# Attention pipeline: rescheduling of the output transpose, output projection and residual across PE, ACT and DVE, with new waits for the shared PSUM bank B

A Trainium2 kernel in raw Bass, reviewed for correctness before it was run.

## The reference

~~~python
import numpy as np
import jax
import jax.numpy as jnp
def _softmax(x, axis=-1):
    return jax.nn.softmax(x, axis=axis)
def _gelu(x):
    return jax.nn.gelu(x, approximate=True)
def _silu(x):
    return jax.nn.silu(x)
def _sigmoid(x):
    return jax.nn.sigmoid(x)
def _layernorm(x, axis=-1, eps=1e-05):
    m = jnp.mean(x, axis=axis, keepdims=True)
    v = jnp.var(x, axis=axis, keepdims=True)
    return (x - m) / jnp.sqrt(v + eps)
def _scatter_add(tgt, idx, src, axis=0):
    return tgt.at[idx].add(src)
def _segment_sum(src, seg, n):
    return jax.ops.segment_sum(src, seg, n)
kernel_name = 'mk_metaformer_d1_conv_nhwc256_r2_303303'
def setup_inputs(seed: int=0):
    np.random.seed(seed)
    _w = jnp.asarray
    def _rec_inputs():
        import jax
        import jax.numpy as jnp
        _gk = jax.random.key(seed)
        x = 7.22e-05 + 1 * jax.random.normal(jax.random.fold_in(_gk, 1), (1, 64, 128, 128), jnp.float32)
        return x
    x = _rec_inputs()
    def _L0_conv_setup():
        import jax, jax.numpy as jnp
        import numpy as np
        C_Z, H_Z, W_Z, NH, C = (64, 128, 128, 4, 32)
        EPS = 1e-05
        key = jax.random.key(seed)
        ks = jax.random.split(key, 8)
        s = 0.02
        return {'pair_rep': jax.random.normal(ks[0], (1, C_Z, H_Z, W_Z), jnp.float32), 'ln_w': jnp.ones((C_Z, H_Z, W_Z), jnp.float32), 'ln_b': jnp.zeros((C_Z, H_Z, W_Z), jnp.float32), 'wq': jax.random.normal(ks[1], (NH * C, C_Z), jnp.float32) * s, 'wk': jax.random.normal(ks[2], (NH * C, C_Z), jnp.float32) * s, 'wv': jax.random.normal(ks[3], (NH * C, C_Z), jnp.float32) * s, 'wb': jax.random.normal(ks[4], (NH, C_Z), jnp.float32) * s, 'wg_w': jax.random.normal(ks[5], (NH * C, C_Z), jnp.float32) * s, 'wg_b': jnp.zeros((NH * C,), jnp.float32), 'wrep_w': jax.random.normal(ks[6], (C_Z, NH * C), jnp.float32) * s, 'wrep_b': jnp.zeros((C_Z,), jnp.float32)}
    _L0_conv_all = _L0_conv_setup()
    _L0_conv_in = {k: v for k, v in _L0_conv_all.items() if k in ('ln_w', 'ln_b', 'wq', 'wk', 'wv', 'wb', 'wg_w', 'wg_b', 'wrep_w', 'wrep_b')}
    del _L0_conv_all
    def _L0_ffn_setup():
        import jax, jax.numpy as jnp
        import numpy as np
        TOP_K = 2
        key = jax.random.key(seed)
        ks = jax.random.split(key, 4)
        B, L, D, H, E = (8, 2048, 128, 512, 8)
        s = 0.02
        return {'x': jax.random.normal(ks[0], (B, L, D), jnp.float32), 'Wg': jax.random.normal(ks[1], (D, E), jnp.float32) * s, 'bg': jnp.zeros((E,), jnp.float32), 'W1': jax.random.normal(ks[2], (E, D, H), jnp.float32) * s, 'b1': jnp.zeros((E, H), jnp.float32), 'W2': jax.random.normal(ks[3], (E, H, D), jnp.float32) * s, 'b2': jnp.zeros((E, D), jnp.float32)}
    _L0_ffn_all = _L0_ffn_setup()
    _L0_ffn_in = {k: v for k, v in _L0_ffn_all.items() if k in ('Wg', 'bg', 'W1', 'b1', 'W2', 'b2')}
    del _L0_ffn_all
    return {'x': x, 'L0_conv_ln_w': _L0_conv_in['ln_w'], 'L0_conv_ln_b': _L0_conv_in['ln_b'], 'L0_conv_wq': _L0_conv_in['wq'], 'L0_conv_wk': _L0_conv_in['wk'], 'L0_conv_wv': _L0_conv_in['wv'], 'L0_conv_wb': _L0_conv_in['wb'], 'L0_conv_wg_w': _L0_conv_in['wg_w'], 'L0_conv_wg_b': _L0_conv_in['wg_b'], 'L0_conv_wrep_w': _L0_conv_in['wrep_w'], 'L0_conv_wrep_b': _L0_conv_in['wrep_b'], 'L0_ffn_Wg': _L0_ffn_in['Wg'], 'L0_ffn_bg': _L0_ffn_in['bg'], 'L0_ffn_W1': _L0_ffn_in['W1'], 'L0_ffn_b1': _L0_ffn_in['b1'], 'L0_ffn_W2': _L0_ffn_in['W2'], 'L0_ffn_b2': _L0_ffn_in['b2']}
def reference(x, L0_conv_ln_w, L0_conv_ln_b, L0_conv_wq, L0_conv_wk, L0_conv_wv, L0_conv_wb, L0_conv_wg_w, L0_conv_wg_b, L0_conv_wrep_w, L0_conv_wrep_b, L0_ffn_Wg, L0_ffn_bg, L0_ffn_W1, L0_ffn_b1, L0_ffn_W2, L0_ffn_b2):
    import jax
    import jax.numpy as jnp
    def _L0_conv_ref(pair_rep, ln_w, ln_b, wq, wk, wv, wb, wg_w, wg_b, wrep_w, wrep_b):
        import jax, jax.numpy as jnp
        import numpy as np
        C_Z, H_Z, W_Z, NH, C = (64, 128, 128, 4, 32)
        EPS = 1e-05
        B = pair_rep.shape[0]
        mu = jnp.mean(pair_rep, axis=(1, 2, 3), keepdims=True)
        var = jnp.var(pair_rep, axis=(1, 2, 3), keepdims=True)
        x = (pair_rep - mu) * jax.lax.rsqrt(var + EPS) * ln_w + ln_b
        def proj(w):
            y = jnp.einsum('oc,bcij->boij', w, x)
            return y.reshape(B, NH, C, H_Z, W_Z)
        q = proj(wq)
        k = proj(wk)
        v = proj(wv)
        g = jax.nn.sigmoid(proj(wg_w) + wg_b.reshape(1, NH, C, 1, 1))
        bias = jnp.einsum('hc,bcij->bhij', wb, x)
        scale = 1.0 / jnp.sqrt(jnp.float32(C))
        scores = jnp.einsum('bhcij,bhcik->bhijk', q, k) * scale + bias[:, :, None, :, :]
        a = jax.nn.softmax(scores, axis=-1)
        o = g * jnp.einsum('bhijk,bhcik->bhcij', a, v)
        o = o.transpose(0, 2, 1, 3, 4).reshape(B, C * NH, H_Z, W_Z)
        return jnp.einsum('oc,bcij->boij', wrep_w, o) + wrep_b.reshape(1, C_Z, 1, 1)
    def _L0_ffn_ref(x, Wg, bg, W1, b1, W2, b2):
        import jax, jax.numpy as jnp
        import numpy as np
        TOP_K = 2
        B, L, D = x.shape
        E = W1.shape[0]
        xf = x.reshape(-1, D)
        gate_logits = xf @ Wg + bg
        top_w, top_i = jax.lax.top_k(gate_logits, TOP_K)
        top_w = jax.nn.softmax(top_w, axis=-1)
        w_dense = jnp.sum(jax.nn.one_hot(top_i, E, dtype=xf.dtype) * top_w[..., None], axis=1)
        out = jnp.zeros_like(xf)
        for e in range(E):
            h = jax.nn.gelu(xf @ W1[e] + b1[e], approximate=False)
            out = out + w_dense[:, e:e + 1] * (h @ W2[e] + b2[e])
        return out.reshape(B, L, D)
    def _gn(v, G=32, eps=1e-05):
        B_, H_, W_, C_ = v.shape
        g = v.reshape(B_, H_, W_, G, C_ // G)
        m = jnp.mean(g, axis=(1, 2, 4), keepdims=True)
        s = jnp.var(g, axis=(1, 2, 4), keepdims=True)
        return ((g - m) / jnp.sqrt(s + eps)).reshape(v.shape)
    def _ln_c(v, eps=1e-06):
        m = jnp.mean(v, axis=-1, keepdims=True)
        s = jnp.var(v, axis=-1, keepdims=True)
        return (v - m) / jnp.sqrt(s + eps)
    def _ln_t(v, eps=1e-05):
        m = jnp.mean(v, axis=-1, keepdims=True)
        s = jnp.var(v, axis=-1, keepdims=True)
        return (v - m) / jnp.sqrt(s + eps)
    def _to_tokens(v):
        B_, H_, W_, C_ = v.shape
        return v.reshape(B_, H_ * W_, C_)
    def _from_tokens(t, like):
        return t.reshape(like.shape)
    x = x + _L0_conv_ref(_ln_c(x), L0_conv_ln_w, L0_conv_ln_b, L0_conv_wq, L0_conv_wk, L0_conv_wv, L0_conv_wb, L0_conv_wg_w, L0_conv_wg_b, L0_conv_wrep_w, L0_conv_wrep_b)
    t = _to_tokens(x)
    t = t + _L0_ffn_ref(_ln_t(t), L0_ffn_Wg, L0_ffn_bg, L0_ffn_W1, L0_ffn_b1, L0_ffn_W2, L0_ffn_b2)
    x = _from_tokens(t, x)
    return x
_drawn_inputs = setup_inputs
def setup_inputs(seed=0):
    import zlib
    import numpy as np
    out = dict(_drawn_inputs(seed))
    spreads = {'L0_conv_ln_w': (1.0, 0.6),
     'L0_conv_ln_b': (0.0, 0.8),
     'L0_conv_wg_b': (0.0, 0.8),
     'L0_conv_wrep_b': (0.0, 0.1),
     'L0_ffn_bg': (0.0, 0.268),
     'L0_ffn_b1': (0.0, 0.473),
     'L0_ffn_b2': (0.0, 0.1)}
    factors = {'L0_conv_wq': 8.0,
     'L0_conv_wk': 8.0,
     'L0_conv_wv': 8.0,
     'L0_conv_wb': 8.0,
     'L0_conv_wg_w': 8.0,
     'L0_conv_wrep_w': 8.0,
     'L0_ffn_W1': 2.858}
    for name, (base, spread) in spreads.items():
        noise = np.random.default_rng([zlib.crc32(name.encode()), seed]).standard_normal(out[name].shape)
        drawn = base * np.exp(spread * noise) if base else spread * noise
        out[name] = jnp.asarray(drawn.astype(out[name].dtype))
    for name, factor in factors.items():
        out[name] = (out[name] * factor).astype(out[name].dtype)
    return out
~~~

## The kernel before

This version passed the check below.

Parts that the change does not touch are left out, as marked.

~~~python
from contextlib import ExitStack
import concourse.bass as bass
from concourse import mybir
P = 128
F32 = mybir.dt.float32
F32R = mybir.dt.float32r
F16 = mybir.dt.float16
I32 = mybir.dt.int32
ALU = mybir.AluOpType
ACT = mybir.ActivationFunctionType
AX_X = mybir.AxisListType.X
RSQRT_SEED = float(0x5F3759DF)
BIG = 3.0e38
class Chain:
    def __init__(self, engine, sem):
        self.engine, self.sem, self.count = engine, sem, 0
    def link(self, instruction):
        self.count += 1
        instruction.then_inc(self.sem, 1)
        self.engine.wait_ge(self.sem, self.count)
def wait(engine, sem, value):
    if isinstance(value, int) and value <= 0:
# ... lines 23 to 32 left out
def build(nc, x, ln_w, ln_b, wq, wk, wv, wb, wg_w, wg_b, wrep_w, wrep_b, Wg, bg, W1, b1, W2, b2, out):
    _, C, H, W = x.shape
    NH = wb.shape[0]
    HC = wq.shape[0]
    D = HC // NH
    HALF = H // 2
    R = 4
    UNITS = H // R
    NQ = R * W
    ROWSTATS = 6
    CH = 4
    CR = HALF // CH
    E, _, HID = W1.shape
    HB = HID // P
    TOKENS = C * H
    TILE = 256
    SLOT_TILES = TOKENS // TILE + E - 1
    TILES = 2 * SLOT_TILES
    ROW = W + 4
    IN_BUFS = 8
    YO_BUFS = 4
    B2_ROWS = 33
    WPIECE = E * HID // UNITS
    assert W == P and H == P and 2 * C == P and HC == P and UNITS % 2 == 0
    with ExitStack() as ctx:
        def sb(name, shape, dt=F32):
            return ctx.enter_context(nc.sbuf_tensor(name, shape, dt))
        def psum(name, shape=(P, 512), dt=F32):
            return ctx.enter_context(nc.psum_tensor(name, list(shape), dt))
        def sem(name):
            return ctx.enter_context(nc.semaphore(name))
# ... lines 64 to 122 left out
        def sba(name, shape, dt=F32):
            return attention_memory.enter_context(nc.sbuf_tensor(name, shape, dt))
# ... lines 125 to 139 left out
        L = [sba(f"L{p}", [P, NH, R, P]) for p in range(2)]
# ... lines 141 to 155 left out
        def sbm(name, shape, dt=F32):
            return ctx.enter_context(nc.sbuf_tensor(name, shape, dt))
# ... lines 158 to 185 left out
        routed = [nc.dram_tensor(f"routed{k}", [SLOT_TILES * TILE, ROW], F32, kind="Internal").ap() for k in range(2)]
        expert_out = [nc.dram_tensor(f"expert_out{k}", [TOKENS + SLOT_TILES * TILE, W], F32, kind="Internal").ap() for k in range(2)]
        S = [psum(f"S{h}") for h in range(NH)]
        PT = [psum(f"PT{i}") for i in range(2)]
        A = psum("A")
        B = psum("B")
        AB = [A, B]
# ... lines 193 to 223 left out
        vg_low = sem("vg_low")
        norm_done = sem("norm_done")
        og_part = sem("og_part")
        res_done = sem("res_done")
        logits_ready = sem("logits_ready")
        exp_done = sem("exp_done")
# ... lines 230 to 235 left out
        ogt_full = sem("ogt_full")
        ogt_ready = sem("ogt_ready")
        oproj_done = sem("oproj_done")
        ffn_in = sem("ffn_in")
        small_in = sem("small_in")
        wsq_ready = sem("wsq_ready")
        b1_summing = sem("b1_summing")
        b1_summed = sem("b1_summed")
        dve_step2 = sem("dve_step2")
        wsq_summed = sem("wsq_summed")
        hscale_ready = sem("hscale_ready")
        w_high = sem("w_high")
        w_split = sem("w_split")
        bgate_spread = sem("bgate_spread")
        blanked = sem("blanked")
        xn_ready = sem("xn_ready")
        rows_scaled = sem("rows_scaled")
        xn_pooled = sem("xn_pooled")
        stage_T = sem("stage_T")
        xnT_ready = sem("xnT_ready")
        lg_full = sem("lg_full")
        gap_ready = sem("gap_ready")
        gate_exp = sem("gate_exp")
        totals_ready = sem("totals_ready")
        totals_summed = sem("totals_summed")
        meta_ready = sem("meta_ready")
        scattered = [sem(f"scattered{k}") for k in range(2)]
        table_ready = sem("table_ready")
        rows_loaded = [sem(f"rows_loaded{b}") for b in range(IN_BUFS)]
        fxT_full = sem("fxT_full")
        fx_high = sem("fx_high")
        fx_ready = sem("fx_ready")
        h_full = sem("h_full")
        gelu_done = sem("gelu_done")
        hh_ready = sem("hh_ready")
        hl_ready = sem("hl_ready")
        y_full = sem("y_full")
        y_ready = sem("y_ready")
        y_sent = [sem(f"y_sent{b}") for b in range(YO_BUFS)]
        y0_in = sem("y0_in")
        y0_added = sem("y0_added")
        y_in = [sem(f"y_in{c}") for c in range(CH)]
        y_added = sem("y_added")
        stored = sem("stored")
        xv = x[0].rearrange("c (f i) j -> f c i j", f=2)
        lwv = ln_w.rearrange("c (f i) j -> f c i j", f=2)
        lbv = ln_b.rearrange("c (f i) j -> f c i j", f=2)
        outv = out[0].rearrange("c (f i) j -> f c i j", f=2)
        LEAD = 8
        def chunk(c):
            return slice(c * CR, (c + 1) * CR)
        block = ctx.enter_context(nc.Block())
        FIRST = 6
        LAST = UNITS + 3
        def attention_steps(step, engine):
            for s in range(FIRST):
                step(s, s % 2)
            with engine.Fori(FIRST // 2, UNITS // 2) as g:
                step(2 * g, 0)
                step(2 * g + 1, 1)
            for s in range(UNITS, LAST):
                step(s, s % 2)
        def unit(s, p, delay, operation, *args):
            u = s - delay
            if not isinstance(u, int) or 0 <= u < UNITS:
                operation(u, (p + delay) % 2, *args)
        def rows(u, p):
            if isinstance(u, int):
                return slice((u // 2) * R, (u // 2) * R + R)
            g0 = (u - p) * (R // 2)
            return bass.ds(g0, R)
        BODY = 8
        LOOPS = (5, 45, 77)
        def tile_steps(engine, step, extra=None):
            assert LOOPS[2] == TILES - 1 and all((b - a) % BODY == 0 for a, b in zip(LOOPS, LOOPS[1:]))
            e = None
            for s in range(-1, LOOPS[0]):
                e = step(s, s % BODY, e)
            for n in range(2):
                with engine.Fori(0, (LOOPS[n + 1] - LOOPS[n]) // BODY) as g:
                    e = None
                    for k in range(BODY):
                        e = step(BODY * g + LOOPS[n] + k, (LOOPS[n] + k) % BODY, e)
                        if n == 1 and extra and k % 2:
                            extra(g, k // 2)
            e = None
            for s in range(LOOPS[2], TILES + 2):
                e = step(s, s % BODY, e)
        def tile_stages(s):
            if not isinstance(s, int):
                return True, True, True, True
            return s + 1 < TILES, 0 <= s < TILES, 1 <= s <= TILES, s >= 2
        def tile_at(t):
            return slice(t, t + 1) if isinstance(t, int) else bass.ds(t, 1)
        def sent_count(b, t):
            return 32 * ((t - b) // YO_BUFS + 1) if t >= b else 0
        def expert_of(engine, table, t, step):
            return engine.value_load(table[0:1, tile_at(t)], min_val=0, max_val=(E - 1) * step)
        GROUPS = HALF // R
        def pool_rows(g):
            return 1 + g % 2
# ... lines 337 to 358 left out
        def _(sp):
# ... lines 360 to 401 left out
            def sent_through(t):
                for b in range(YO_BUFS):
                    wait(sp, y_sent[b], sent_count(b, t))
            def load_rows(t):
                slot, n = divmod(t, SLOT_TILES)
                wait(sp, y_sent[t % YO_BUFS], sent_count(t % YO_BUFS, t - IN_BUFS))
                sp.dma_start(rows_in[t % IN_BUFS], routed_v[slot][n]).then_inc(rows_loaded[t % IN_BUFS], 16)
            LATER = SLOT_TILES + IN_BUFS
# ... lines 410 to 435 left out
        def _(pool):
# ... lines 437 to 464 left out
            def copy_x1(u, p):
                if p == 0:
                    wait(pool, xs_ready, u)
                    nc.gpsimd.tensor_copy(xf[:].rearrange("p (r w) -> p r w", w=W), x1[:, rows(u, 0), :]).then_inc(xf_ready, 1)
            def low_x(u, p):
                hi = slice(p * C, (p + 1) * C)
                lo = slice((1 - p) * C, (2 - p) * C)
                pool.wait_ge(xs_high, u + 1)
                wait(pool, og_ready, 2 * (u - 2))
                nc.gpsimd.tensor_tensor(xs[p][lo], xf[hi], xs[p][hi], ALU.subtract).then_inc(xs_ready, 1)
            def gate(u, p, half):
                pool.wait_ge(norm_done, 2 * u + half + 1)
                if half == 0:
                    wait(pool, ogt_full, u - 1)
                    pool.wait_ge(xs_ready, min(u + 3, UNITS) if isinstance(u, int) else u + 3)
                k = slice(2 * half, 2 * half + 2)
                nc.gpsimd.tensor_tensor(og[p][:, k, :], gt[p][:, k, :], on[half][:], ALU.mult).then_inc(og_part, 1)
# ... lines 482 to 515 left out
            for t in range(SLOT_TILES):
                for i in range(due[t - 1] if t else 0, min(HALF, due[t])):
                    scatter_rows(1, i)
                send_rows(t)
# ... lines 520 to 522 left out
        def _(act):
# ... lines 524 to 542 left out
            for c in range(CH):
                act.wait_ge(x1_ready, c + 1)
                for k in range(2 if c < CH // 2 else 0):
                    last = nc.scalar.activation(square_junk.rearrange("p (r w) -> p r w", w=W),
                                                x1[:, c * CR + k * CR // 2:c * CR + (k + 1) * CR // 2, :],
                                                ACT.Square, accum_out=xsq[:, 2 * c + k:2 * c + k + 1])
                    if c == CH // 2 - 1 and k == 1:
                        last.then_inc(squares_ready, 1)
                    else:
                        chain.link(last)
                for n in range(c * (CR // R), (c + 1) * (CR // R)):
                    act.wait_ge(bias_done, n + 1)
                    nc.scalar.activation(bias_rows[:, n * NQ:(n + 1) * NQ], S[n % 4][0:2 * NH, :], ACT.Copy).then_inc(bias_copied, 1)
            def high_x(u, p):
                act.wait_ge(xf_ready, (u - p) // 2 + 1)
                wait(act, vg_full, 2 * (u - 1))
                hi = slice(p * C, (p + 1) * C)
                nc.scalar.activation(xs[p][hi], xf[hi], ACT.Copy).then_inc(xs_high, 1)
            def copy_qk(u, p, n):
                act.wait_ge(qk_full, 2 * u + n + 1)
                if n == 0:
                    wait(act, s_full, 2 * (u - 1))
                nc.scalar.activation(qk[n][p][:], A[:], ACT.Copy).then_inc(qk_ready, 1)
            def gate_and_high_v(u, p, half):
                act.wait_ge(vg_full, 2 * u + half + 1)
                wait(act, og_ready, 2 * (u - 2) + half + 1)
                av = A[:].rearrange("p (r s c) -> p r s c", r=2, s=2)
                nc.scalar.activation(gt[p][:, 2 * half:2 * half + 2, :], av[:, :, 1, :], ACT.Tanh, scale=0.5)
                nc.scalar.activation(vh[p][:, 2 * half:2 * half + 2, :, 0:D],
                                     av[:, :, 0, :].rearrange("p r (h d) -> p r h d", d=D), ACT.Copy).then_inc(vg_high, 1)
            def high_p(u, p, i):
                act.wait_ge(pt_full, 4 * u + i + 1)
                wait(act, pv_done, 4 * u + i - 1)
                nc.scalar.activation(ph[i % 2][:], PT[i % 2][:], ACT.Copy).then_inc(ph_ready, 1)
            def exponentials(u, p, h):
                act.wait_ge(logits_ready, 4 * u + h + 1)
                for i in range(R):
                    last = nc.scalar.activation(L[p][:, h, i, :], L[p][:, h, i, :], ACT.Exp, scale=-1.0,
                                                bias=lmin[p][:, h * R + i:h * R + i + 1])
                last.then_inc(exp_done, 1)
            def copy_og(u, p):
                act.wait_ge(ogt_full, u + 1)
                wait(act, oproj_done, u)
                nc.scalar.activation(ogT[:], B[:], ACT.Copy).then_inc(ogt_ready, 1)
            def step(s, p):
                unit(s, p, 2, exponentials, 3)
                unit(s, p, 1, gate_and_high_v, 0)
                unit(s, p, 2, high_p, 0)
                unit(s, p, 0, high_x)
                unit(s, p, 2, high_p, 1)
                unit(s, p, 1, gate_and_high_v, 1)
                unit(s, p, 3, copy_og)
                unit(s, p, 1, exponentials, 0)
                unit(s, p, 0, copy_qk, 0)
                unit(s, p, 1, exponentials, 1)
                unit(s, p, 0, copy_qk, 1)
                unit(s, p, 2, high_p, 2)
                unit(s, p, 2, high_p, 3)
                unit(s, p, 1, exponentials, 2)
            attention_steps(step, act)
            for g in range(GROUPS):
                act.wait_ge(stage_T, g + 1)
                wait(act, lg_full, g - 1)
                nc.scalar.activation(xnT[g % 2], PT[g % 2][:], ACT.Copy).then_inc(xnT_ready, 1)
            act.wait_ge(gap_ready, 1)
            nc.scalar.activation(gate_e[:], key[:], ACT.Exp).then_inc(gate_exp, 1)
            act.wait_ge(ffn_in, 32)
            act.wait_ge(res_done, UNITS)
            for n in range(2):
                raw = w_raw[n][:].rearrange("p a r w -> p (a r w)")
                last = nc.scalar.activation(w_h[n][:].rearrange("p e b d -> p (e b d)"), raw, ACT.Square,
                                            accum_out=wsq[:, n:n + 1])
                if n == 0:
                    chain.link(last)
                else:
                    last.then_inc(wsq_ready, 1)
            act.wait_ge(hscale_ready, 1)
            for n in range(2):
                nc.scalar.activation(w_h[n][:].rearrange("p e b d -> p (e b d)"), w_raw[n][:].rearrange("p a r w -> p (a r w)"),
                                     ACT.Copy, scale=hscale[:, n:n + 1]).then_inc(w_high, 1)
            def tile_step(s, m, _=None):
                tokens, first, second, weighting = tile_stages(s)
                q = m % 2
                if tokens:
                    t, p = s + 1, 1 - q
                    act.wait_ge(fxT_full, t + 1)
                    nc.scalar.activation(fx_h[p][:], AB[p][:, 0:TILE], ACT.Copy).then_inc(fx_high, 1)
                if first:
                    t, p = s, q
                    e = expert_of(act, b1_at, s, HB)
                    for pair in range(2):
                        act.wait_ge(h_full, 2 * t + pair + 1)
                        for k in range(2):
                            b = 2 * pair + k
                            last = nc.scalar.activation(hf[p][:, b, :], S[2 * p + pair][:, k * TILE:(k + 1) * TILE], ACT.Gelu,
                                                        scale=inv_hscale[:, 0:1], bias=b1_flat[:, bass.ds(e + b, 1)])
                        last.then_inc(gelu_done, 1)
                if weighting:
                    t, p, b = s - 2, q, (m - 2) % YO_BUFS
                    wait(act, y_sent[b], sent_count(b, t - YO_BUFS) if isinstance(t, int) else (t - b) * (32 // YO_BUFS))
                    act.wait_ge(y_full, t + 1)
                    for k in range(2):
                        last = nc.scalar.activation(yo[b][:, k, :], PT[p][:, k * P:(k + 1) * P], ACT.Copy,
                                                    scale=rows_in[(m - 2) % IN_BUFS][:, k, W:W + 1])
                    last.then_inc(y_ready, 1)
            act.wait_ge(table_ready, 2)
# ... lines 649 to 651 left out
        def _(dve):
            chain = Chain(dve, dve_step)
            for c in range(CH):
                loaded = range(c, c + 1) if c < CH - 2 else range(c, CH) if c == CH - 2 else range(0)
                for n in loaded:
                    dve.wait_ge(x_in[n], 32)
# ... lines 658 to 707 left out
                k = slice(f * C, (f + 1) * C)
                last = nc.vector.tensor_tensor(w4l[k, f], w4[k], w4h[k], ALU.subtract)
            chain.link(last)
            dve.wait_ge(wrep_transposed, 1)
            for f in range(2):
                last = nc.vector.tensor_scalar(wrepT[:, f * C:(f + 1) * C], PT[1][:, 0:C], inv_scales[:, 2:3], 0.5, ALU.mult, ALU.mult)
            chain.link(last)
            nc.vector.tensor_copy(turn[0][:], scales[:, 0:1]).then_inc(weights_ready, 1)
            def low_v(u, p, half):
                dve.wait_ge(vg_high, 2 * u + half + 1)
                av = A[:].rearrange("p (r s c) -> p r s c", r=2, s=2)
                nc.vector.tensor_tensor(vl[p][:, 2 * half:2 * half + 2, :, 0:D],
                                        av[:, :, 0, :].rearrange("p r (h d) -> p r h d", d=D),
                                        vh[p][:, 2 * half:2 * half + 2, :, 0:D], ALU.subtract).then_inc(vg_low, 1)
            def low_p(u, p, i):
                dve.wait_ge(ph_ready, 4 * u + i + 1)
                nc.vector.tensor_tensor(pl[i % 2][:], PT[i % 2][:], ph[i % 2][:], ALU.subtract).then_inc(pl_ready, 1)
            def logits(u, p, h):
                if h % 2 == 0:
                    dve.wait_ge(s_full, 2 * u + h // 2 + 1)
                    if h == 0:
                        wait(dve, pt_full, 4 * (u - 1))
                    if h == 0 and isinstance(u, int) and u == 0:
                        dve.wait_ge(bias_in, 2 * 2 * NH * 16)
                        chain.link(nc.vector.tensor_scalar(biasN[:], biasN[:], bias_scale[:, 0:1], None, ALU.mult))
                    nc.vector.memset(turn[h // 2][:], 0.0)
                for i in range(R):
                    last = nc.vector.tensor_tensor_reduce(
                        out=L[p][:, h, i, :], in0=S[h][:, i * P:(i + 1) * P], in1=biasN[:, h, :],
                        scale=logit_scale[:, 0:1], scalar=BIG, op0=ALU.add, op1=ALU.min,
                        accum_out=lmin[p][:, h * R + i:h * R + i + 1])
                last.then_inc(logits_ready, 1)
            def normalise(u, p, half):
                dve.wait_ge(pv_done, 4 * u + 2 * half + 2)
                ov = B[:, 0:2 * NH * (D + 1)].rearrange("p (r h d) -> p r h d", r=2, h=NH)
                wait(dve, og_ready, 2 * u + half - 1)
                nc.vector.reciprocal(rden[half][:], ov[:, :, :, D]).then_inc(rden_ready, 1)
                dve.wait_ge(rden_ready, 2 * u + half + 1)
                nc.vector.tensor_tensor(on[half][:].rearrange("p r (h d) -> p r h d", d=D), ov[:, :, :, 0:D],
                                        rden[half][:].unsqueeze(3).broadcast_to([P, 2, NH, D]), ALU.mult).then_inc(norm_done, 1)
            def residual(u, p):
                dve.wait_ge(oproj_done, u + 1)
                k = slice(p * C, (p + 1) * C)
                dst = xt[k, rows(u, p), :].rearrange("p r w -> p (r w)")
                nc.vector.scalar_tensor_tensor(dst, B[k, :], brep[k, 0:1], dst, ALU.add, ALU.add).then_inc(res_done, 1)
            def step(s, p):
                unit(s, p, 1, logits, 1)
                unit(s, p, 2, low_p, 0)
                unit(s, p, 2, low_p, 1)
                unit(s, p, 1, low_v, 1)
                unit(s, p, 1, logits, 2)
                unit(s, p, 3, residual)
                unit(s, p, 1, logits, 3)
                unit(s, p, 2, normalise, 0)
                unit(s, p, 2, low_p, 2)
                unit(s, p, 2, low_p, 3)
                unit(s, p, 0, logits, 0)
                unit(s, p, 2, normalise, 1)
                unit(s, p, 0, low_v, 0)
            def step_and_statistics(s, p):
                step(s, p)
                if isinstance(s, int) and UNITS <= s <= UNITS + 1:
                    complete = (s - 3 + 1) // 2 * R
                    dve.wait_ge(res_done, s - 2)
                    row_statistics(24 * (s - UNITS), min(24 * (s - UNITS + 1), complete))
            attention_steps(step_and_statistics, dve)
            row_statistics(48, HALF - R)
            dve.wait_ge(res_done, UNITS)
            chain.count = 0
            chain.sem = dve_step2
            chain.link(nc.vector.memset(pay[:, :, W + 2:ROW], 0.0))
            chain.link(row_statistics(HALF - R, HALF))
            row_scales(chain, slice(0, HALF), 1e-5)
            nc.vector.tensor_copy(gtmp[:, 0:1], rstd[:, 0:1]).then_inc(rows_scaled, 1)
            for g in range(GROUPS):
                for i in range(g * R, (g + 1) * R - pool_rows(g)):
                    last = nc.vector.tensor_scalar(pay[:, i, 0:W], xt[:, i, :], mean[:, i:i + 1], rstd[:, i:i + 1],
                                                   ALU.subtract, ALU.mult)
                last.then_inc(xn_ready, 1)
            dve.wait_ge(bgate_spread, 1)
            chain.link(nc.vector.tensor_copy(bgate_all[:], B[:, E:2 * E]))
            dve.wait_ge(lg_full, GROUPS)
            dve.wait_ge(const_ready, 1)
            rows_e = [P, HALF, E]
            spread = lambda v: v.unsqueeze(2).broadcast_to(rows_e)
            chain.link(nc.vector.tensor_tensor(lg[:], S[2][:].rearrange("p (i e) -> p i e", e=E),
                                                bgate_all[:].unsqueeze(1).broadcast_to(rows_e), ALU.add))
            for k in range(2):
                chain.link(nc.vector.tensor_reduce(top[k][:], lg[:], AX_X, ALU.max))
                chain.link(nc.vector.tensor_tensor(r_a[:], lg[:], spread(top[k][:]), ALU.is_equal))
                chain.link(nc.vector.tensor_tensor(r_b[:], r_a[:], order8[:].unsqueeze(1).broadcast_to(rows_e), ALU.mult))
                chain.link(nc.vector.tensor_reduce(key[:], r_b[:], AX_X, ALU.max))
                chain.link(nc.vector.tensor_tensor(oh[k][:], r_b[:], spread(key[:]), ALU.is_equal))
                if k == 0:
                    chain.link(nc.vector.scalar_tensor_tensor(lg[:], oh[0][:], -BIG, lg[:], ALU.mult, ALU.add))
            nc.vector.tensor_tensor(key[:], top[1][:], top[0][:], ALU.subtract).then_inc(gap_ready, 1)
            def route(k):
                src, dst, other = oh[k], r_b, picked
                step_rows = 1
                while step_rows < HALF:
                    nc.vector.tensor_copy(dst[:, 0:step_rows, :], src[:, 0:step_rows, :])
                    chain.link(nc.vector.tensor_tensor(dst[:, step_rows:, :], src[:, step_rows:, :], src[:, 0:HALF - step_rows, :], ALU.add))
                    src, dst, other = dst, other, dst
                    step_rows *= 2
                assert src is picked
                nc.vector.tensor_tensor(r_b[:], picked[:], oh[k][:], ALU.subtract).then_inc(totals_ready, 1)
                dve.wait_ge(totals_ready, k + 1)
                dve.wait_ge(totals_summed, 2 * k + 2)
                chain.link(nc.vector.tensor_copy(counts[:], B[:, 0:2 * E]))
                tf, tg, th = tiles_f
                chain.link(nc.vector.tensor_scalar(tiles_i[:], counts[:, E:2 * E], float(TILE - 1), None, ALU.add))
# ... lines 819 to 821 left out
                for d in (1, 2, 4):
                    nc.vector.tensor_copy(b[:, 0:d], a[:, 0:d])
                    chain.link(nc.vector.tensor_tensor(b[:, d:], a[:, d:], a[:, 0:E - d], ALU.add))
                    a, b = b, (th if a is tf else a)
                inclusive = a
                chain.link(nc.vector.tensor_tensor(first_row[:], inclusive[:], tf[:], ALU.subtract))
# ... lines 828 to 907 left out
        def _(pe):
# ... lines 909 to 918 left out
            for n in range(HALF // R):
                if n % (CR // R) == 0:
                    pe.wait_ge(x1_ready, n // (CR // R) + 1)
                if n == HALF // R - 3:
                    pe.wait_ge(sums_ready, 1)
                    nc.tensor.matmul(B[:, 0:4], ones[:], sums[:, 0:4], start=True, stop=True).then_inc(squares_summed, 1)
                wait(pe, bias_copied, n - 3)
                nc.tensor.matmul(S[n % 4][0:2 * NH, :], wb_sb[:], x1[:, n * R:(n + 1) * R, :].rearrange("p r w -> p (r w)"),
                                 start=True, stop=True).then_inc(bias_done, 1)
            pe.wait_ge(weights_ready, 1)
            def project_qk(u, p, n):
                if n == 0:
                    wait(pe, vg_low, 2 * u)
                    pe.wait_ge(xs_ready, u + 1)
                else:
                    pe.wait_ge(qk_ready, 2 * u + 1)
                nc.tensor.matmul(A[:], w4h[:, n, :], xs[p][:], start=True, stop=False)
                nc.tensor.matmul(A[:], w4l[:, p, n, :], xs[p][:], start=False, stop=True).then_inc(qk_full, 1)
            def project_vg(u, p, half):
                if half == 0:
                    pe.wait_ge(qk_ready, 2 * u + 2)
                else:
                    pe.wait_ge(vg_low, 2 * u + 1)
                av = A[:].rearrange("p (r s c) -> p r s c", r=2, s=2)
                flags = dict(skip_group_check=True)
                for r in range(2):
                    i = 2 * half + r
                    xi = xs[p][:, i * P:(i + 1) * P]
                    nc.tensor.matmul(A[:, r * 256:(r + 1) * 256], xi, w4h[:, 2:4, :], start=r == 0, stop=False, **flags)
                    nc.tensor.matmul(A[:, r * 256:(r + 1) * 256], xi, w4l[:, p, 2:4, :], start=False, stop=False, **flags)
                for part in (bg_h, bg_l):
                    last = nc.tensor.matmul(av[:, :, 1, :], ones_r[:], part[:].unsqueeze(1).broadcast_to([P, 2, P]),
                                            start=False, stop=part is bg_l, **flags)
                last.then_inc(vg_full, 1)
            def scores(u, p, pair):
                if pair == 0:
                    pe.wait_ge(qk_ready, 2 * u + 2)
                wait(pe, logits_ready, 4 * (u - 1) + 2 * pair + 2)
                q, k = (qk[n][p] for n in range(2))
                for i in range(R):
                    c = slice(i * P, (i + 1) * P)
                    for h in (2 * pair, 2 * pair + 1):
                        d = slice(h * D, (h + 1) * D)
                        last = nc.tensor.matmul(S[h][:, c], q[d, c], k[d, c], start=True, stop=True)
                last.then_inc(s_full, 1)
            def transpose_p(u, p, i):
                if i == 0:
                    pe.wait_ge(exp_done, 4 * u + 4)
                wait(pe, pl_ready, 4 * u + i - 1)
                for h in range(NH):
                    last = nc.tensor.transpose(PT[i % 2][:, h * P:(h + 1) * P], L[p][:, h, i, :], identity[:])
                last.then_inc(pt_full, 1)
            def values(u, p, i):
                pe.wait_ge(pl_ready, 4 * u + i + 1)
                if i % 2 == 0:
                    pe.wait_ge(vg_low, 2 * u + i // 2 + 1)
                if i == 0:
                    wait(pe, res_done, u)
                if i == 2:
                    pe.wait_ge(norm_done, 2 * u + 1)
                for h in range(NH):
                    k = slice(h * P, (h + 1) * P)
                    o = ((i % 2) * NH + h) * (D + 1)
                    dst = B[:, o:o + D + 1]
                    nc.tensor.matmul(dst, ph[i % 2][:, k], vh[p][:, i, h, :], start=True, stop=False)
                    nc.tensor.matmul(dst, ph[i % 2][:, k], vl[p][:, i, h, :], start=False, stop=False)
                    last = nc.tensor.matmul(dst, pl[i % 2][:, k], vh[p][:, i, h, :], start=False, stop=True)
                last.then_inc(pv_done, 1)
            def transpose_og(u, p):
                pe.wait_ge(og_ready, 2 * u + 2)
                for i in range(R):
                    last = nc.tensor.transpose(B[:, i * P:(i + 1) * P], og[p][:, i, :], identity[:])
                last.then_inc(ogt_full, 1)
            def project_out(u, p):
                pe.wait_ge(ogt_ready, u + 1)
                nc.tensor.matmul(B[:], wrepT[:], ogT[:], start=True, stop=True).then_inc(oproj_done, 1)
            def step(s, p):
                unit(s, p, 0, project_qk, 0)
                unit(s, p, 2, transpose_p, 2)
                unit(s, p, 3, project_out)
                unit(s, p, 0, project_qk, 1)
                unit(s, p, 2, values, 0)
                unit(s, p, 2, transpose_p, 3)
                unit(s, p, 2, values, 1)
                unit(s, p, 0, scores, 0)
                unit(s, p, 2, values, 2)
                unit(s, p, 0, project_vg, 0)
                unit(s, p, 2, values, 3)
                unit(s, p, 1, transpose_p, 0)
                unit(s, p, 1, transpose_p, 1)
                unit(s, p, 0, project_vg, 1)
                unit(s, p, 2, transpose_og)
                unit(s, p, 0, scores, 1)
            attention_steps(step, pe)
            pe.wait_ge(res_done, UNITS)
            pe.wait_ge(small_in, 16 * (E + 4))
            nc.tensor.matmul(B[:, E:2 * E], ones[0:1, :], bgate_row[:], start=True, stop=True).then_inc(bgate_spread, 1)
            def transpose_rows(g):
                pe.wait_ge(xn_ready, g + 1)
                pe.wait_ge(xn_pooled, g + 1)
                wait(pe, xnT_ready, g - 1)
                for i in range(R):
                    last = nc.tensor.transpose(PT[g % 2][:, i * P:(i + 1) * P], pay[:, g * R + i, 0:W], identity[:])
                last.then_inc(stage_T, 1)
            def gate_logits(g):
                pe.wait_ge(xnT_ready, g + 1)
                for i in range(R):
                    n = g * R + i
                    last = nc.tensor.matmul(S[2][:, n * E:(n + 1) * E], xnT[g % 2][:, i * P:(i + 1) * P], wg_sb[:],
                                            start=True, stop=True)
                last.then_inc(lg_full, 1)
            for g in range(GROUPS):
                transpose_rows(g)
                if g:
                    gate_logits(g - 1)
            gate_logits(GROUPS - 1)
            for k in range(2):
                pe.wait_ge(totals_ready, k + 1)
                nc.tensor.matmul(B[:, 0:E], before[:], picked[:, HALF - 1, :], start=True, stop=True).then_inc(totals_summed, 1)
                nc.tensor.matmul(B[:, E:2 * E], ones[:], picked[:, HALF - 1, :], start=True, stop=True).then_inc(totals_summed, 1)
            pe.wait_ge(wsq_ready, 1)
            nc.tensor.matmul(A[:, 0:2], ones[:], wsq[:], start=True, stop=True).then_inc(wsq_summed, 1)
            pe.wait_ge(b1_summing, 1)
            nc.tensor.matmul(B[:, 0:1], ones[:], b1_sum[:], start=True, stop=True).then_inc(b1_summed, 1)
            b2_flat = b2_parts[:].rearrange("o e b d -> o (e b d)")
            w1_h, w1_l, w2_h, w2_l = (w[:].rearrange("p e b d -> p (e b d)") for w in (w_h[0], w_l[0], w_h[1], w_l[1]))
            def tile_step(s, m, e_second=None):
                tokens, first, second, weighting = tile_stages(s)
                q = m % 2
                e_first = None
                if tokens:
                    t, p, b = s + 1, 1 - q, (m + 1) % IN_BUFS
                    pe.wait_ge(rows_loaded[b], 16 * (t // IN_BUFS + 1) if isinstance(t, int) else (t - b) * (16 // IN_BUFS) + 16)
                    for k in range(2):
                        last = nc.tensor.transpose(AB[p][:, k * P:(k + 1) * P], rows_in[b][:, k, 0:W], identity[:])
                    last.then_inc(fxT_full, 1)
                if first:
                    t, p = s, q
                    e_first = expert_of(pe, w_at, s, HID)
# ... lines 1058 to 1066 left out
                if second:
                    t, p = s - 1, 1 - q
                    if e_second is None:
                        e_second = expert_of(pe, w_at, s - 1, HID)
                    wait(pe, y_ready, t - 1)
                    nc.tensor.matmul(PT[p][:, 0:2 * P].rearrange("p (k d) -> p k d", k=2), ones_x[:],
                                     b2_flat[0:B2_ROWS, bass.ds(e_second, P)].unsqueeze(1).broadcast_to([B2_ROWS, 2, P]),
# ... lines 1074 to 1087 left out
INPUTS = ["x", "L0_conv_ln_w", "L0_conv_ln_b", "L0_conv_wq", "L0_conv_wk", "L0_conv_wv", "L0_conv_wb", "L0_conv_wg_w",
          "L0_conv_wg_b", "L0_conv_wrep_w", "L0_conv_wrep_b", "L0_ffn_Wg", "L0_ffn_bg", "L0_ffn_W1", "L0_ffn_b1",
          "L0_ffn_W2", "L0_ffn_b2"]
def kernel(**inputs):
# ... lines 1092 to 1096 left out
    for name in INPUTS:
        a = np.ascontiguousarray(inputs[name])
        arrays[f"in_{name}"] = a
        args.append(nc.dram_tensor(f"in_{name}", a.shape, mybir.dt.from_np(a.dtype), kind="ExternalInput").ap())
    out = nc.dram_tensor("out", list(inputs["x"].shape), F32, kind="ExternalOutput").ap()
# ... lines 1102 to 1105 left out
~~~

## The change

In the output tail of each attention unit, the transpose of the gated output and the residual are moved one step later, and the copy to SBUF and the projection later within their step, so that PE need not wait for the gate chain at the end of a step. Bank `B` is now shared in time between two units: the transpose of unit u goes between the two value halves of unit u+1, and the projection of unit u after the second half. New waits on `norm_done` and `ogt_ready` and a weakened wait on `res_done` hand the bank over, and `LAST` grows by one step to drain the longer pipeline.

~~~diff
--- before.py
+++ after.py
@@ -285,9 +285,9 @@
         def chunk(c):
             return slice(c * CR, (c + 1) * CR)
         block = ctx.enter_context(nc.Block())
         FIRST = 6
-        LAST = UNITS + 3
+        LAST = UNITS + 4
         def attention_steps(step, engine):
             for s in range(FIRST):
                 step(s, s % 2)
             with engine.Fori(FIRST // 2, UNITS // 2) as g:
@@ -590,15 +590,15 @@
                 unit(s, p, 2, high_p, 0)
                 unit(s, p, 0, high_x)
                 unit(s, p, 2, high_p, 1)
                 unit(s, p, 1, gate_and_high_v, 1)
-                unit(s, p, 3, copy_og)
                 unit(s, p, 1, exponentials, 0)
                 unit(s, p, 0, copy_qk, 0)
                 unit(s, p, 1, exponentials, 1)
                 unit(s, p, 0, copy_qk, 1)
                 unit(s, p, 2, high_p, 2)
                 unit(s, p, 2, high_p, 3)
+                unit(s, p, 3, copy_og)
                 unit(s, p, 1, exponentials, 2)
             attention_steps(step, act)
             for g in range(GROUPS):
                 act.wait_ge(stage_T, g + 1)
@@ -751,13 +751,13 @@
                 dst = xt[k, rows(u, p), :].rearrange("p r w -> p (r w)")
                 nc.vector.scalar_tensor_tensor(dst, B[k, :], brep[k, 0:1], dst, ALU.add, ALU.add).then_inc(res_done, 1)
             def step(s, p):
                 unit(s, p, 1, logits, 1)
+                unit(s, p, 4, residual)
                 unit(s, p, 2, low_p, 0)
                 unit(s, p, 2, low_p, 1)
                 unit(s, p, 1, low_v, 1)
                 unit(s, p, 1, logits, 2)
-                unit(s, p, 3, residual)
                 unit(s, p, 1, logits, 3)
                 unit(s, p, 2, normalise, 0)
                 unit(s, p, 2, low_p, 2)
                 unit(s, p, 2, low_p, 3)
@@ -766,10 +766,10 @@
                 unit(s, p, 0, low_v, 0)
             def step_and_statistics(s, p):
                 step(s, p)
                 if isinstance(s, int) and UNITS <= s <= UNITS + 1:
-                    complete = (s - 3 + 1) // 2 * R
-                    dve.wait_ge(res_done, s - 2)
+                    complete = (s - 3) // 2 * R
+                    dve.wait_ge(res_done, s - 3)
                     row_statistics(24 * (s - UNITS), min(24 * (s - UNITS + 1), complete))
             attention_steps(step_and_statistics, dve)
             row_statistics(48, HALF - R)
             dve.wait_ge(res_done, UNITS)
@@ -972,11 +972,12 @@
                 pe.wait_ge(pl_ready, 4 * u + i + 1)
                 if i % 2 == 0:
                     pe.wait_ge(vg_low, 2 * u + i // 2 + 1)
                 if i == 0:
-                    wait(pe, res_done, u)
+                    wait(pe, res_done, u - 1)
                 if i == 2:
                     pe.wait_ge(norm_done, 2 * u + 1)
+                    wait(pe, ogt_ready, u)
                 for h in range(NH):
                     k = slice(h * P, (h + 1) * P)
                     o = ((i % 2) * NH + h) * (D + 1)
                     dst = B[:, o:o + D + 1]
@@ -985,30 +986,32 @@
                     last = nc.tensor.matmul(dst, pl[i % 2][:, k], vh[p][:, i, h, :], start=False, stop=True)
                 last.then_inc(pv_done, 1)
             def transpose_og(u, p):
                 pe.wait_ge(og_ready, 2 * u + 2)
+                pe.wait_ge(norm_done, min(2 * u + 3, 2 * UNITS) if isinstance(u, int) else 2 * u + 3)
                 for i in range(R):
                     last = nc.tensor.transpose(B[:, i * P:(i + 1) * P], og[p][:, i, :], identity[:])
                 last.then_inc(ogt_full, 1)
             def project_out(u, p):
                 pe.wait_ge(ogt_ready, u + 1)
+                pe.wait_ge(norm_done, min(2 * u + 4, 2 * UNITS) if isinstance(u, int) else 2 * u + 4)
                 nc.tensor.matmul(B[:], wrepT[:], ogT[:], start=True, stop=True).then_inc(oproj_done, 1)
             def step(s, p):
                 unit(s, p, 0, project_qk, 0)
                 unit(s, p, 2, transpose_p, 2)
-                unit(s, p, 3, project_out)
                 unit(s, p, 0, project_qk, 1)
                 unit(s, p, 2, values, 0)
                 unit(s, p, 2, transpose_p, 3)
                 unit(s, p, 2, values, 1)
                 unit(s, p, 0, scores, 0)
+                unit(s, p, 3, transpose_og)
                 unit(s, p, 2, values, 2)
                 unit(s, p, 0, project_vg, 0)
                 unit(s, p, 2, values, 3)
                 unit(s, p, 1, transpose_p, 0)
                 unit(s, p, 1, transpose_p, 1)
+                unit(s, p, 3, project_out)
                 unit(s, p, 0, project_vg, 1)
-                unit(s, p, 2, transpose_og)
                 unit(s, p, 0, scores, 1)
             attention_steps(step, pe)
             pe.wait_ge(res_done, UNITS)
             pe.wait_ge(small_in, 16 * (E + 4))
~~~

## The check

The check is the build for the chip, then a run in the instruction-level simulator with its race detector on. The run must end, and the outputs must be finite and agree with the reference within bounds. The ways it can end:

A. it passes
B. a data race: two accesses to the same memory (SBUF, PSUM or DRAM) that nothing orders, a PSUM bank conflict among them
C. a semaphore race: a wait that different increments can meet, or an increment or clear that is not ordered with a wait and can change what the wait sees
D. deadlock or hang: instructions wait on each other for ever, whether the build finds the cycle, the simulator stops, or the run times out
E. NaN or inf turns up in an output or on the way
F. wrong values: finite, but they differ from the reference by more than the check allows
G. a read of memory that was never written or still holds another tile's data, or an access out of bounds
H. the build refuses the kernel: no space, an operand or instruction that the hardware rules do not allow, or a check of the builder such as low-precision accumulation
I. the chip stops the program with an error

## The review, before the run

**Bank B, steady state (PE step s).** The writers run in this order: `values(s-2,0..1)`, `transpose_og(s-3)`, `values(s-2,2..3)`, `project_out(s-3)`. Each handover needs the previous reader to have finished.
- `project_out(s-4)` to `values(s-2,0)`: the reader is `residual(s-4)`, which brings `res_done` to s-3. `wait(pe, res_done, u - 1)` with u = s-2 asks for s-3. Safe.
- `values(s-2,1)` to `transpose_og(s-3)`: the wait `norm_done >= 2(s-3)+3` is normalise(s-2, half 0). Safe.
- `transpose_og(s-3)` to `values(s-2,2)`: `wait(pe, ogt_ready, u)` is copy_og(s-3). Safe.
- `values(s-2,3)` to `project_out(s-3)`: `norm_done >= 2(s-3)+4` is normalise(s-2, half 1). Safe.

**Head.** `values(1,0)` at s=3 has `res_done` 0, so that wait is skipped. It still waits for `pl_ready` 5, from low_p(1,0), which DVE issues after normalise(0,1). The kernel already relies on in-order completion within an engine through its `last.then_inc` pattern. Safe.

**Tail (UNITS = 32, LAST = 36).** This place deserves the least trust. In the steady state `transpose_og` has no wait on `res_done` of its own. It is protected from the previous projection's reader at least by `values(s-2,0)`, which stands before it in the same step and waits.
- At s=33, PE runs values(31), transpose_og(30) and finally project_out(30), which fills `B[:]`.
- Its reader, residual(30), now has delay 4 and runs in DVE step 34.
- At s=34, `values` would be unit 32, so `unit` drops it and its `res_done` wait with it. PE's next emitted work is transpose_og(31).
- transpose_og(31) waits for `og_ready` 64 and `norm_done` min(65, 64) = 64. Both come from normalise(31,1) in DVE step 33, before residual(30). project_out(30) already waited for `norm_done` 64.
- `og_ready` 64 comes from Pool's gate of unit 31, whose visible waits are `norm_done`, `ogt_full` and `xs_ready`. None follows residual(30).

So nothing orders transpose_og(31)'s write of `B` after `residual(30)` reads `B[k, :]`; `res_done` 31 is missing. The window is wide. After normalise(31,1), DVE runs `row_statistics(24, 48)` at s=33 before it reaches residual(30), while PE needs only the short Pool gate. PE would probably overwrite the projection first, so unit 30's residual would also be wrong. PE writing while DVE reads the same bank and quadrants is also the collision that the Trainium skill's PSUM page describes.

**Deadlock.** ACT reaches copy_og(s-3) after high_p(s-2,3), which needs transpose_p(s-2,3) and `pv_done` 4u+2. Both precede transpose_og on PE. project_out needs normalise(s-2,1), which precedes low_v(s,0) on DVE, and project_vg(s,1) follows project_out. residual(s-4) needs a projection from PE step s-1. No cycle found. The clamps to 2·UNITS are reachable.

**Other buffers.**
- `og[p]`: gate(u) waits for `ogt_full` u-1, so transpose_og(u-2) is done. Safe.
- `ogT`: copy_og(u) waits for `oproj_done` u. Safe.
- `A`, `PT` and `S` keep their waits and relative order.
- Row statistics: at s=32, 29 units are done, giving 14 pairs and 56 rows; 24 are read. At s=33, 60 rows are complete and 48 are needed. `row_statistics(48, 60)` needs units to 29, covered by `res_done` 30. Safe.
- After attention, PE waits for `res_done` UNITS before it reuses `B`.

**Counts.** Every moved operation still runs 32 times per increment site. The parity for delay 4 equals the step's own, so `rows` and `k` are right.

**Numerics, shapes, uninitialised reads.** Operands and dtypes are unchanged. Each matmul group in `B` is opened and closed before the next user.

Chances: A 5%, B 87%, C 1%, D 2%, E 0.5%, F 3%, G 0.5%, H 0.5%, I 0.5%.

Forecast: B

## The result

The version failed with a data race.

~~~text
PsumBankConflict: PSUM bank conflict (core 0): DVE READ(B) and the earlier PE WRITE(B) both use PSUM bank 7, partitions 0-31, and nothing orders them: the earlier instruction is PE instruction #3254 and engine DVE is only synchronized with PE instructions through #3250. Two engines may not access one 2048-byte PSUM bank within the same 32-partition quadrant at the same time, reads included and whether or not their bytes overlap (here partitions 0-127 on PE and 0-63 on DVE): the bank is one single-ported RAM per partition and the hardware does not arbitrate. On trn2 the NEFF runs to completion and NRT reports TRAINIUM_NC_ERROR_TYPE_PSUM_COLLISION (NRT_EXEC_COMPLETED_WITH_ERR, code 1004), a colliding read can return corrupted data and a colliding Activation or DVE write is mostly dropped; measured for every pairing of a PE write, an Activation read or write and a DVE read or write in one block, clean across quadrants and across banks. Order the two with a semaphore wait, or put them on different banks. (neuron-cc's scheduler fences such pairs, in a pass concourse does not run; Tile serializes the accesses to each PSUM bank.)
Prior Instruction I-6093 :  PE Matmult out=[dt.float32@B_set+384:[[512, 128], [1, 128]]] in=[dt.float32@identity_set:[[128, 128], [1, 128]], dt.float32@og1_set+384:[[512, 128], [1, 128]]] start_tensor_calc=True stop_tensor_calc=True is_transpose=True tile_size=(128, 128) tile_position=(0, 0)  update:S[ogt_full]++1
Current Instruction I-4173 : DVE TensorScalarPtr wait:S[oproj_done]>=31 out=[dt.float32@xt_set+7680:[[8192, 64], [1, 512]]] in=[dt.float32@B_set:[[512, 64], [1, 512]], dt.float32@brep_set:[[1, 64], [1, 1]], dt.float32@xt_set+7680:[[8192, 64], [1, 512]]] op0=AluOpType.add reverse0=False op1=AluOpType.add reverse1=False apply_transpose=False is_tensor_scalar_addr=False is_scalar_tensor_tensor=True is_tensor_tensor_scan=False negate_second_output=False  update:S[res_done]++1
~~~

## The repair

A later version passed the same check. Against the failing version:

~~~diff
--- before.py
+++ after.py
@@ -981,18 +981,20 @@
                     k = slice(h * P, (h + 1) * P)
                     o = ((i % 2) * NH + h) * (D + 1)
                     dst = B[:, o:o + D + 1]
                     nc.tensor.matmul(dst, ph[i % 2][:, k], vh[p][:, i, h, :], start=True, stop=False)
                     nc.tensor.matmul(dst, ph[i % 2][:, k], vl[p][:, i, h, :], start=False, stop=False)
                     last = nc.tensor.matmul(dst, pl[i % 2][:, k], vh[p][:, i, h, :], start=False, stop=True)
                 last.then_inc(pv_done, 1)
             def transpose_og(u, p):
                 pe.wait_ge(og_ready, 2 * u + 2)
+                if isinstance(u, int) and u == UNITS - 1:
+                    pe.wait_ge(res_done, u)
                 pe.wait_ge(norm_done, min(2 * u + 3, 2 * UNITS) if isinstance(u, int) else 2 * u + 3)
                 for i in range(R):
                     last = nc.tensor.transpose(B[:, i * P:(i + 1) * P], og[p][:, i, :], identity[:])
                 last.then_inc(ogt_full, 1)
             def project_out(u, p):
                 pe.wait_ge(ogt_ready, u + 1)
                 pe.wait_ge(norm_done, min(2 * u + 4, 2 * UNITS) if isinstance(u, int) else 2 * u + 4)
                 nc.tensor.matmul(B[:], wrepT[:], ogT[:], start=True, stop=True).then_inc(oproj_done, 1)
             def step(s, p):
~~~

## Why

**The fault.** In the version before, `transpose_og` had delay 2 and stood in the same step as `values` of the same unit. `values` waited with `wait(pe, res_done, u)`, so the residual of unit u-1 had read `B` before unit u wrote any of it. The change moves `transpose_og` to delay 3 and `residual` to delay 4, and weakens the wait to `wait(pe, res_done, u - 1)`. From then on, one wait that keeps `transpose_og(u)` behind `residual(u-1)` is the one inside `values(u+1,0)`, which asks for `res_done` u. That guard belongs to the next unit.

UNITS is 32, so unit 31 has no next unit. `unit` runs an operation only for `0 <= u < UNITS`, and `values(32)` is dropped together with its wait.

The order of events in the tail is as follows.
- PE step 33 runs `values(31,0)`, which waits for `res_done` 30. Later in that step `project_out(30)` fills `B` and raises `oproj_done` to 31.
- `residual(30)` reads `B` in DVE step 34.
- PE step 34 begins, as far as work is emitted, with `transpose_og(31)`. Its waits are `og_ready` 64 and `norm_done` min(65, 64) = 64. `normalise(31,1)` raises `norm_done` to 64 in DVE step 33, before `residual(30)`.

So no wait holds the four transposes back until `residual(30)` has read the projection.

**The message fits.** The DVE instruction waits for `S[oproj_done]>=31`, reads 64 partitions of `B` from partition 0, and writes at `xt_set+7680`. 7680 is 60 × 128, row 60, and `(u // 2) * R` gives 60 for u = 30, whose parity 0 selects the lower partitions. The PE instruction is a transpose from `og1_set+384` to `B_set+384` that updates `ogt_full`. That is the fourth transpose of an odd unit, and with `values` absent the trace gives unit 31. The message lists the PE write as the earlier instruction and the DVE read as the current one, so the transposes were ahead of the read. The four-instruction gap between #3250 and #3254 is consistent with `project_out(30)` followed by four transposes, but how the numbering treats waits is not shown.

**The repair.** The added lines are `if isinstance(u, int) and u == UNITS - 1:` and `pe.wait_ge(res_done, u)`. They make `transpose_og(31)` wait for `res_done` 31, which `residual(30)` raises. Step 34 lies in the unrolled tail, so u is an int and the condition holds exactly once. This puts back the missing edge, so it cures the hazard and does not merely quiet the checker: the projection is read before it is overwritten.

No cycle arises. The one wait in `residual(30)` is for `oproj_done` 31, from PE step 33. It stands first among the emitted operations of DVE step 34 and needs nothing from `transpose_og(31)`.

Every line the repair adds serves this one edge. Earlier units are left to the waits they already had, and the later version passed with them so.

**What is not settled.** The run stopped at this message, so the output values of the failing version are not shown. The increments of `og_ready` lie in lines left out. The checker's finding that nothing orders the two shows that they supply no such edge.

## On a chip

Yes: the Trainium skill's PSUM page says that a PE write and a VectorE read in one bank and quadrant at the same time are not arbitrated, end in `PSUM_COLLISION` with status 1004, and can return wrong data to the read. Even without overlap in time, the code lets the transposes overwrite the projection that `residual(30)` still has to add. No chip run is shown.

## The review in hindsight

The review was right in letter, place and mechanism. The deciding step was to check who supplies each ordering edge once the pipeline drains: "At s=34, `values` would be unit 32, so `unit` drops it and its `res_done` wait with it." It first noted that `transpose_og` has "no wait on `res_done` of its own" and then counted the last steps with real unit numbers. It named the missing value, `res_done` 31, which is exactly the wait the repair adds.

Its estimate that PE would overwrite the projection first agrees with the message, where the PE write is the earlier instruction. It called only Pool's "visible" waits free of `residual(30)`, which was the right limit, since the increments of `og_ready` are in lines left out. No real flaw shows in the trace of the tail steps that carried the forecast.

## What to carry to other kernels

When a software pipeline is deepened and a wait is moved or weakened, list for every shared buffer which instruction carries the wait that protects it. If that wait belongs to the next unit's operation, trace the drain steps with real numbers, because the last unit has no next one and its guard disappears. In PSUM, check this by bank and quadrant, and where a guard is gone, give that trip its own wait on the semaphore of the previous reader.
